# A change to a kernel

A Trainium2 kernel in raw Bass. Each change is traced through the code before it is run; then its result is given, and at the end why.

## The inputs

From the reference program:

~~~python
kernel_name = 'mk_flamingo_gated_d1_seqx_r2_437b8b'
~~~

The reference program's inputs, by name, type and shape:

~~~text
x: float32 [8, 1024, 512]
ctx_768: float32 [8, 1024, 384]
g_xattn: float32 [1]
g_ffn: float32 [1]
L0_xattn_Wq: float32 [512, 512]
L0_xattn_Wk: float32 [384, 512]
L0_xattn_Wv: float32 [384, 512]
L0_xattn_Wo: float32 [512, 512]
L0_xattn_bo: float32 [512]
L0_ffn_Wq: float32 [512, 512]
L0_ffn_bq: float32 [512]
L0_ffn_Wk: float32 [512, 512]
L0_ffn_bk: float32 [512]
L0_ffn_Wv: float32 [512, 512]
L0_ffn_bv: float32 [512]
L0_ffn_Wp: float32 [512, 512]
L0_ffn_bp: float32 [512]
L0_ffn_Wr: float32 [15, 512]
L0_ffn_br: float32 [15]
L0_ffn_Ws: float32 [2, 512]
L0_ffn_bs: float32 [2]
L0_ffn_temperature: float32 [16, 1, 1]
L0_ffn_query_embedding: float32 [16, 1, 32]
~~~

## The kernel

This version passes the check below. Parts that the changes do not touch are left out, as marked.

~~~python
from contextlib import ExitStack
import concourse.bass as bass
from concourse import mybir
F32 = mybir.dt.float32
F32R = mybir.dt.float32r
ACT = mybir.ActivationFunctionType
ALU = mybir.AluOpType
AX = mybir.AxisListType
B, N, DM, DC = 8, 1024, 512, 384
P = 128
TT = N // P
HALF = N // 2
NG = DM // P
STEPS = 2 * TT
EPS = 1e-5
NE = 15
GC = 18
SH = 16
TOPK = 3
class Phase:
    def __init__(self, ffn):
        self.ffn = ffn
        self.D = 32 if ffn else 64
        self.G = P // self.D
        self.PAIRS = self.G // 2
        self.KC = (DM if ffn else DC) // P
        self.W = 4 if ffn else 0
        self.SCALE = float(self.D) ** -0.5
        self.SLOTS = 2 if ffn else 4
        self.MROW = 96 if ffn else 64
        self.NP = 10 if ffn else 8
        self.ADDER = ["dve", "pool", "pool", "pool"] if ffn else ["pool", "dve"]
        self.MX0 = 2
        self.SUM = 32 if ffn else 64
    def q_copies(self):
        return [("hi", 0, 0), ("lo", 32, 0), ("hi", 64, 0)] if self.ffn else [("hi", 0, 0), ("lo", 64, 0), ("hi", 0, 1)]
    def k_copies(self):
        return [("hi", 0, 1), ("hi", 32, 1), ("lo", 64, 1)] if self.ffn else [("hi", 0, 2), ("hi", 64, 2), ("lo", 0, 3)]
    def max_operands(self):
        return (0, 1, 96) if self.ffn else (0, 2, 128)
    def score_passes(self):
        return [(1, 0)] if self.ffn else [(2, 0), (3, 1)]
    def m_stack(self):
        return 0 if self.ffn else 1
    def one_stack(self):
        return 1 if self.ffn else 3
def maxima(ph, g):
    return [("mx", g, e, t, j) for e in range(ph.G) for t in range(TT) for j in range(2)]
def chunks(ph, kind):
    return ph.KC if kind == "pk" else NG
def projected(ph, g, kind):
    s = []
    for n in range(2):
        s += [(kind, g, n, c) for c in range(chunks(ph, kind))]
        if kind == "pk":
            s += [("pkl", g, n)]
        elif ph.ffn:
            s += [("ss", g, n), ("s2", g, n), ("s3", g, n)]
        else:
            s += [("pql", g, n)]
    return s
def normalised(ph):
    s = [] if ph.ffn else [("xl", 0), ("cx", 0), ("xl", 1), ("cx", 1)]
    for n in range(2):
        s += [("xl", 2 + n), ("ln", n), ("l2", n)]
        for k in range(NG):
            s += [("tr", n, k), ("trl", n, k)]
    return s
def spread(slots, items, first, last):
    for i, it in enumerate(items):
        slots[first + i * (last - first) // len(items)].append(it)
def schedule(ph, this, following):
    if not this:
        s = [("wl", 0)] + normalised(ph) + projected(ph, 0, "pq") + projected(ph, 0, "pk")
        return s + [("sd", 0), ("wl", 1)] + maxima(ph, 0) + [("nm", 0), ("mt", 0), ("ml", 0), ("md", 0)]
    s = [("wv", 0)]
    slots = [[] for _ in range(TT)]
    spread(slots, projected(ph, 1, "pq") + projected(ph, 1, "pk"), 0, TT - 1)
    for t in range(TT):
        s += slots[t] + [("vp", t)]
    s += [("wo", 0), ("sd", 1), ("wl", 2)]
    per = ph.G + 1
    tail = []
    s += [("S", 0, e) for e in range(ph.G)]
    for g in range(NG):
        slots = [[] for _ in range(per * STEPS)]
        if g + 1 < NG:
            spread(slots, maxima(ph, g + 1), ph.MX0 * per, (STEPS - 2) * per - 1)
            slots[(STEPS - 2) * per] += [("nm", g + 1), ("mt", g + 1), ("ml", g + 1), ("md", g + 1)]
        if g + 2 < NG:
            spread(slots, projected(ph, g + 2, "pq") + projected(ph, g + 2, "pk"), 5 * per, (STEPS - 1) * per)
            slots[-1] += [("wl", (g + 3) % NG)] if g + 3 < NG or following else []
        elif g == 2 and following:
            spread(slots, normalised(ph), 1 * per, (STEPS - 1) * per)
        elif g == 3 and following:
            spread(slots, projected(ph, 0, "pq") + projected(ph, 0, "pk"), 0, 6 * per)
            slots[6 * per] += [("sd", 0), ("wl", 1)]
            m = maxima(ph, 0)
            now = len(m) * 3 // 4
            spread(slots, m[:now], 8 * per, STEPS * per)
            tail = m[now:] + [("nm", 0), ("mt", 0), ("ml", 0), ("md", 0)]
        for st in range(STEPS):
            T = g * STEPS + st
            for e in range(ph.G):
                if T + 1 < NG * STEPS:
                    s += [("S", T + 1, e)]
                s += slots[st * per + e]
            h = T // TT - 1
            s += [("ad", T), ("PV", T)]
            behind = slots[st * per + ph.G]
            if T % TT == 0 and h >= 0:
                s += [("sm", h // 2, h % 2)] + behind[:1] + [("ev", h // 2, h % 2)] + behind[1:]
            else:
                s += behind
        if g + 2 < NG:
            s += [("sd", g + 2)]
    s += [("xr", 0)] + tail[:len(tail) // 2] + [("sm", NG - 1, 1), ("ev", NG - 1, 1)] + tail[len(tail) // 2:]
    if ph.ffn:
        for t in range(TT):
            s += [("hs", t, 0), ("gt", t)]
        s += [("gm", 0)]
    for t in range(TT):
        s += [("hs", t, 1), ("xb", t), ("op", t)]
    return s
class Order:
    def __init__(self, ph, items):
        self.items = items
        self.pos = {it: i for i, it in enumerate(items)}
        assert len(self.pos) == len(items)
        lower = {"tr": "trl", "pk": "pkl", "ss": "s2", "mt": "ml", "sm": "ev"}
        if not ph.ffn:
            lower["pq"] = "pql"
        by_act = ("pq",) if ph.ffn else ("vp",)
        self.bank, self.before, self.full, self.first, emptied = {}, {}, {}, {}, {}
        last, used = [None] * 3, [-3, -2, -1]
        for at, it in enumerate(items):
            kind = it[0]
            if kind not in ("tr", "pq", "pk", "ss", "vp", "mx", "mt", "sm", "gt", "op"):
                continue
            unit = self.unit(it)
            if unit not in self.bank:
                ring = {"mx": (0, 1), "sm": (0, 1), "mt": (0, 1), "vp": (0, 1), "op": (0, 1, 2)}.get(kind, (2,))
                b = min(ring, key=lambda x: used[x])
                self.bank[unit], self.before[unit], self.first[unit] = b, last[b], at
                last[b] = unit
            used[self.bank[unit]] = at
            if (kind in ("pq", "pk") and it[3] < chunks(ph, kind) - 1) or (kind == "gt" and it[1] < TT - 1):
                continue
            self.full[unit] = len(self.full) + 1
            emptied[("gm", 0) if kind == "gt" else (lower[kind],) + unit[1:] if kind in lower else it] = unit
        counts = {"act": 0, "dve": 0}
        self.drained = {}
        where = {}
        for at, it in enumerate(items):
            if it in emptied:
                engine = "act" if it[0] in by_act else "dve"
                counts[engine] += 1
                self.drained[emptied[it]] = (engine, counts[engine])
                where[emptied[it]] = at
        for unit, prior in self.before.items():
            assert prior is None or where[prior] < self.first[unit]
    @staticmethod
    def unit(it):
        return ("gt",) if it[0] == "gt" else it[:3] if it[0] in ("pq", "pk") else it
    def nth(self, it, by, same=lambda x: True):
        if it not in self.pos or self.pos[it] > self.pos[by]:
            return 0
        return [x for x in self.items if x[0] == it[0] and same(x)].index(it) + 1
    def so_far(self, kind, by, same=lambda x: True):
        return sum(1 for x in self.items[:self.pos[by]] if x[0] == kind and same(x))
def split_weights(nc, weights, w_split):
    with ExitStack() as ctx:
        sb = lambda name, shape, dt: ctx.enter_context(nc.sbuf_tensor(name, shape, dt))
        sem = lambda name: ctx.enter_context(nc.semaphore(name))
        raw = sb("w_raw", [P, NG, DM], F32)
        hi = sb("w_hi", [P, NG, DM], F32R)
        lo = sb("w_lo", [P, NG, DM], F32R)
        raw_in, hi_ok, lo_ok, out_ok = sem("w_raw_in"), sem("w_hi_ok"), sem("w_lo_ok"), sem("w_out_ok")
        with nc.Fori(0, 8) as w:
            with nc.Block() as block:
                @block.sync
                def _(sp):
                    sp.dma_start(raw[:], weights[bass.ds(w, 1)].rearrange("a (k p) c -> p (a k) c", p=P)).then_inc(raw_in, 16)
                    sp.wait_ge(lo_ok, 1)
                    for part, src in enumerate((hi, lo)):
                        for g in range(NG):
                            sp.dma_start(w_split[bass.ds(w, 1), part, g].rearrange("a p k c -> p (a k) c"),
                                         src[:, :, g * P:(g + 1) * P].bitcast(F32)).then_inc(out_ok, 16)
                    sp.wait_ge(out_ok, 2 * NG * 16)
                @block.scalar
                def _(act):
                    act.wait_ge(raw_in, 16)
                    act.activation(hi[:], raw[:], ACT.Copy).then_inc(hi_ok, 1)
                @block.vector
                def _(dve):
                    dve.wait_ge(raw_in, 16)
                    dve.wait_ge(hi_ok, 1)
                    dve.tensor_tensor(lo[:], raw[:], hi[:].bitcast(F32), ALU.subtract).then_inc(lo_ok, 1)
            for s in (raw_in, hi_ok, lo_ok, out_ok):
                nc.sync.sem_clear(s)
            nc.all_engine_barrier()
def attention_phase(nc, ph, x_in, ctxT, w_split, bias_row, gate_scalar, x_out, small):
    ffn, D, G, KC = ph.ffn, ph.D, ph.G, ph.KC
    NCOPY = 6 * 16
    HALVES = 2 * NG
    pre = "f_" if ffn else "x_"
    with ExitStack() as ctx:
        sb = lambda name, shape, dt=F32: ctx.enter_context(nc.sbuf_tensor(pre + name, shape, dt))
        made = []
        def sem(name, cleared=True):
            s = ctx.enter_context(nc.semaphore(pre + name))
            if cleared:
                made.append(s)
            return s
        xs = sb("xs", [P, TT // 2, DM])
        raw = xs[:].rearrange("p (t a) d -> p t (a d)", a=2)
# ... lines 217 to 225 left out
        stack = sb("stack", [P, 2, G * ph.SLOTS, N], F32R)
        cq = {h: sb(f"cq_{h}", [P, N], F32R) for h in ("hi", "lo")}
        ck = {h: sb(f"ck_{h}", [P, N], F32R) for h in ("hi", "lo")}
# ... lines 229 to 231 left out
        NACC = 2 * G
# ... lines 233 to 258 left out
            gm = sb("gm", [P, TT, 2])
            top = sb("top", [P, TT, 8])
            g1 = sb("g1", [P, 4, TT])
            sw = sb("sw", [P, TT, 2])
            sc = sb("sc", [P, TT])
        acc = ctx.enter_context(nc.psum_tensor(pre + "acc", [P, 2, HALF], F32))
        scores = ctx.enter_context(nc.psum_tensor(pre + "scores", [P, 3, HALF], F32))
        aux = ctx.enter_context(nc.psum_tensor(pre + "aux", [P, 3, HALF], F32))
        def split_slot(t):
            c = cq if t % 4 < 2 else ck
            return [c[half][:, t % 2 * HALF:(t % 2 + 1) * HALF].rearrange("p (g c) -> p g c", g=NG) for half in ("hi", "lo")]
        def splits(t, r):
            return t + 1 + (TT * r if ffn else 0)
        def outputs(t):
            first = t // (TT // 2)
            pieces = vh[:, 0:HALVES, :].rearrange("p (g n) c -> p g n c", n=2)
            return pieces[:, :, first, t % (TT // 2) * P:(t % (TT // 2) + 1) * P]
        def exp_buffer(T, e):
            if T % TT == 0:
                return added[:, (T // TT % 2) * G + e, :], None
            m = (T - T // TT - 1) * G + e
            prior = None
            if m >= ph.NP:
                s, head = divmod(m - ph.NP, G)
                prior = (s + s // (TT - 1) + 1, head)
            return probs[:, m % ph.NP, :], prior
        def adds(T, e):
            mine = [h for h in range(G) if ph.ADDER[h] == ph.ADDER[e]]
            return (T - T // TT - 1) * len(mine) + mine.index(e) + 1
        c_in, c_ms, c_act, c_dve = (sem(n, False) for n in ("c_in", "c_ms", "c_act", "c_dve"))
        c_abs = sem("c_abs", False)
        n_const = 2 + (2 + 3 + 1 + G if ffn else 0)
        with nc.Block() as block:
            @block.sync
            def _(sp):
                sp.dma_start(tg[:], gate_scalar.partition_broadcast(P)).then_inc(c_in, 16)
                sp.dma_start(bo[:], bias_row.partition_broadcast(P)).then_inc(c_in, 16)
                if ffn:
                    sp.dma_start(bv[:], small["bv"].partition_broadcast(P)).then_inc(c_in, 16)
                    sp.dma_start(bg[:], small["bg"].partition_broadcast(P)).then_inc(c_in, 16)
                    for dst, name in ((bq, "bq"), (bk, "bk"), (emb, "emb")):
                        sp.dma_start(dst[:], small[name]).then_inc(c_in, 16)
                    sp.dma_start(wg[:], small["wg"].rearrange("(k p) c -> p k c", p=P)).then_inc(c_in, 16)
                    for e in range(G):
                        sp.dma_start(tau[e * D:(e + 1) * D, :], small["temp"][e].partition_broadcast(D)).then_inc(c_in, 16)
            @block.gpsimd
            def _(pool):
                pool.memset(ident[:], 0.0).then_inc(c_ms, 1)
                pool.memset(ones[:], 1.0).then_inc(c_ms, 1)
                pool.wait_ge(c_ms, 2)
                pool.affine_select(out=ident[:], in_=ident[:], compare_op=ALU.not_equal, fill=1.0, base=0,
                                   pattern=[[-1, P]], channel_multiplier=1).then_inc(c_ms, 1)
            @block.vector
            def _(dve):
                done = [0]
                def link(ins):
                    done[0] += 1
                    ins.then_inc(c_dve, 1)
                    dve.wait_ge(c_dve, done[0])
                for par in range(2):
                    for e in range(G):
                        for slot in (ph.m_stack(), ph.one_stack()):
                            link(dve.memset(stack[ph.MROW:P, par, e * ph.SLOTS + slot, :].bitcast(F32), 0.0))
                        link(dve.memset(stack[ph.MROW:ph.MROW + 1, par, e * ph.SLOTS + ph.one_stack(), :].bitcast(F32), 1.0))
                if ffn:
                    link(dve.memset(blk[:], 0.0))
                    for e in range(G):
                        link(dve.memset(blk[e * D:(e + 1) * D, e * D:(e + 1) * D], 1.0))
                dve.wait_ge(c_act, 1)
                link(dve.tensor_scalar(bo[:], bo[:], tg[:, 0:1], None, ALU.mult))
                if ffn:
                    link(dve.tensor_scalar(tmp[:, 0], tau[:], -1.0, None, ALU.mult))
                    dve.tensor_tensor(tmp[:, 0], tau[:], tmp[:, 0], ALU.min).then_inc(c_abs, 1)
                    dve.wait_ge(c_act, 3)
                    link(dve.tensor_scalar(tau[:], tau[:], 0.0, None, ALU.max))
                    link(dve.tensor_tensor(tau[:], tau[:], tmp[:, 2], ALU.add))
                    link(dve.tensor_tensor(et[:], emb[:], tau[:], ALU.mult))
                    link(dve.tensor_copy(wg_hi[:], wg[:]))
                    link(dve.tensor_tensor(wg_lo[:], wg[:], wg_hi[:].bitcast(F32), ALU.subtract))
            @block.scalar
            def _(act):
                act.wait_ge(c_in, 16 * n_const)
                act.activation(tg[:], tg[:], ACT.Tanh).then_inc(c_act, 1)
                act.preload_act_table_set("natural_log_exp_and_others")
                if ffn:
                    act.wait_ge(c_abs, 1)
                    act.activation(tmp[:, 1], tmp[:, 0], ACT.Exp).then_inc(c_act, 1)
                    act.wait_ge(c_act, 2)
                    act.activation(tmp[:, 2], tmp[:, 1], ACT.Ln, bias=1.0).then_inc(c_act, 1)
        xs_loaded = [sem(f"xs_loaded{i}") for i in range(4)]
        x_again = [sem(f"x_again{i}") for i in range(TT)]
# ... lines 350 to 355 left out
        rstd_in, rstd_ok = sem("rstd_in"), sem("rstd_ok")
        aux_full = sem("aux_full")
        emptied = {"act": sem("emptied_by_act"), "dve": sem("emptied_by_dve")}
        hi_ok = sem("hi_ok")
        sq_ok, y_ok, qn_ok, qs_ok, qlo_ok = (sem(n) for n in ("sq_ok", "y_ok", "qn_ok", "qs_ok", "qlo_ok"))
        nm_ok = sem("nm_ok")
        scored, probs_ok, weighed = sem("scored"), sem("probs_ok"), sem("weighed")
        added_ok = {"dve": sem("added_by_dve"), "pool": sem("added_by_pool")}
        rinv_ok, out_ok = sem("rinv_ok"), sem("out_ok")
        h_hi_ok, h_lo_ok, biased = sem("h_hi_ok"), sem("h_lo_ok"), sem("biased")
        gated = sem("gated")
        gates_in, gates_exp = sem("gates_in"), sem("gates_exp")
        act_chain, dve_chain = sem("act_chain"), sem("dve_chain")
        def turn(sched, x_this, out_this, x_next, ctx_next):
            o = Order(ph, sched)
            MAKES_HI = ("tr", "pk") if ffn else ("tr", "pk", "pq")
            hi_units = [u for u in o.full if u[0] in MAKES_HI]
            q_units = [u for u in o.full if u[0] == "pq"]
            ends = lambda it: it[0] not in ("pq", "pk") or it[3] == chunks(ph, it[0]) - 1
            mine = lambda g: lambda x: x[1] % 2 == g % 2
            def wait_full(eng, unit):
                eng.wait_ge(aux_full, o.full[unit])
            def wait_emptied(eng, unit):
                who, n = o.drained[unit]
                eng.wait_ge(emptied[who], n)
            def wait_stacked(eng, g, e, by):
                n = o.nth(("sd", g), by, mine(g))
                if n:
                    eng.wait_ge(stacked[g % 2][e], NCOPY * n)
            def wait_copies_left(eng, by):
                before = [x for x in sched[:o.pos[by]] if x[0] == "sd"]
                if before:
                    for e in range(G):
                        wait_stacked(eng, before[-1][1], e, by)
            with nc.Block() as block:
                @block.sync
                def _(sp):
                    for it in sched:
# ... lines 394 to 407 left out
                        elif kind == "wl":
# ... lines 409 to 411 left out
                            for what in range(2):
                                for part in range(2):
                                    sp.dma_start(wqk[:, what, part].bitcast(F32), w_split[ph.W + what, part, g]).then_inc(w_loaded, 16)
                        elif kind in ("wv", "wo"):
                            if kind == "wo":
# ... lines 417 to 420 left out
                        elif kind == "sd":
# ... lines 422 to 424 left out
                            if ffn:
                                sp.wait_ge(qlo_ok, q_units.index(("pq", g, 1)) + 1)
                            else:
                                wait_emptied(sp, ("pq", g, 1))
                            wait_emptied(sp, ("pk", g, 1))
                            for e in range(G):
                                for src, copies in ((cq, ph.q_copies()), (ck, ph.k_copies())):
# ... lines 432 to 445 left out
                        elif kind == "op":
# ... lines 447 to 449 left out
                            if t < TT // 2:
                                sp.wait_ge(stored[t], 16)
                                sp.dma_start(xs[:, t, :], x_this.rearrange("a (t p) d -> p (a t) d", p=P)[:, t + TT // 2, :]).then_inc(x_again[t + TT // 2], 16)
                    sp.wait_ge(w_loaded, 64 * sum(x[0] == "wl" for x in sched))
                    for i in range(2):
                        rows = sum(x[0] == "md" and x[1] % 2 == i for x in sched)
                        if rows:
                            sp.wait_ge(m_stacked[i], G * 16 * rows)
                    if x_this is not None:
                        for t in range(TT // 2, TT):
                            sp.wait_ge(stored[t], 16)
                def add(eng, name, T):
                    for e in range(G):
                        if ph.ADDER[e] != name:
                            continue
                        onto, _ = exp_buffer(T - T % TT, e)
                        eng.wait_ge(probs_ok, T * G + e + 1)
                        if T % TT == 1:
                            eng.wait_ge(weighed, T)
                        else:
                            eng.wait_ge(added_ok[name], adds(T - 1, e))
                        eng.tensor_tensor(onto, onto, exp_buffer(T, e)[0], ALU.add).then_inc(added_ok[name], 1)
                @block.gpsimd
                def _(pool):
                    for it in sched:
                        kind = it[0]
                        if kind == "cx":
                            for k in range(2 * it[1], min(2 * it[1] + 2, KC)):
                                pool.wait_ge(ctx_hi_ok, k + 1)
                                pool.tensor_tensor(kv_lo[:, k, :], raw[:, k % 2, :], kv_hi[:, k, :].bitcast(F32), ALU.subtract).then_inc(ctx_lo_ok, 1)
                        elif kind == "s3":
                            _, g, n = it
                            pool.wait_ge(qs_ok, 2 * q_units.index(("pq", g, n)) + 2)
                            q = slice(n * HALF, (n + 1) * HALF)
                            pool.tensor_tensor(cq["lo"][:, q], qy[:, n], cq["hi"][:, q].bitcast(F32), ALU.subtract).then_inc(qlo_ok, 1)
                        elif kind == "ad" and it[1] % TT:
                            add(pool, "pool", it[1])
                        elif kind == "hs":
                            t = it[1]
                            hi, lo = split_slot(t)
                            pool.wait_ge(h_hi_ok, splits(t, it[2]))
                            pool.tensor_tensor(lo, outputs(t), hi.bitcast(F32), ALU.subtract).then_inc(h_lo_ok, 1)
                        elif kind == "xb":
                            t = it[1]
                            pool.wait_ge(x_again[t], 16)
                            pool.tensor_tensor(xs[:, t % (TT // 2), :], xs[:, t % (TT // 2), :], bo[:], ALU.add).then_inc(biased, 1)
                @block.tensor
                def _(pe):
                    def bank(it):
                        unit = o.unit(it)
                        if o.before[unit] and o.first[unit] == o.pos[it]:
                            wait_emptied(pe, o.before[unit])
                        return aux[:, o.bank[unit], :]
                    def product(out, lhs, rhs, tiles, whole):
                        for k in tiles:
                            for i, (a, c) in enumerate(((0, 0), (0, 1), (1, 0))):
                                ins = pe.matmul(out, lhs(a, k), rhs(c, k), start=k == 0 and i == 0, stop=k == whole - 1 and i == 2)
                        return ins
                    xT, kvT = (xT_hi, xT_lo), (kv_hi, kv_lo)
                    def wait_source(keys):
                        if keys and not ffn:
                            if made_context:
                                pe.wait_ge(ctx_lo_ok, KC)
                        elif made_x:
                            wait_emptied(pe, ("tr", 1, NG - 1))
                    made_context = made_x = False
                    for it in sched:
# ... lines 517 to 519 left out
                        elif kind == "tr":
                            _, n, k = it
                            made_x = (n, k) == (1, NG - 1)
                            pe.wait_ge(normed, n + 1)
                            out = bank(it)
                            for i in range(TT // 2):
                                ins = pe.transpose(out[:, i * P:(i + 1) * P], xs[:, i, k * P:(k + 1) * P], ident[:])
                            ins.then_inc(aux_full, 1)
                        elif kind in ("pq", "pk"):
                            _, g, n, c0 = it
                            what = int(kind == "pk")
                            if c0 == 0:
                                loads = o.nth(("wl", g), it)
                                if loads:
                                    pe.wait_ge(w_loaded, 64 * loads)
                                wait_source(what)
                            src = kvT if what else xT
# ... lines 537 to 559 left out
                        elif kind == "mt":
                            g = it[1]
                            out = bank(it)
                            pe.wait_ge(nm_ok, o.nth(("nm", g), it))
                            pe.transpose(out[0:G * TT, 0:P], nm[:], ident[:]).then_inc(aux_full, 1)
                        elif kind == "S":
                            _, T, e = it
                            g, s = divmod(T, STEPS)
                            n, jt = divmod(s, TT)
                            if s == 0 and e == 0 and o.nth(("md", g), it, mine(g)):
                                pe.wait_ge(m_stacked[g % 2], G * 16 * o.nth(("md", g), it, mine(g)))
                            u = T * G + e
                            if u >= 3:
                                pe.wait_ge(probs_ok, u - 2)
                            passes = ph.score_passes()
                            for a, (ks, qs) in enumerate(passes):
# ... lines 576 to 579 left out
                        elif kind == "PV":
                            T = it[1]
                            h, jt = divmod(T, TT)
                            g = h // 2
                            pe.wait_ge(probs_ok, (T + 1) * G)
                            if T == 0:
                                wait_emptied(pe, ("vp", TT - 1))
                            if jt == 0 and h >= 2:
                                pe.wait_ge(out_ok, h - 1)
                            for e in range(G):
                                ins = pe.matmul(acc[e * D:(e + 1) * D, h % 2, :], v[:, g, jt * P + e * D:jt * P + (e + 1) * D],
                                                exp_buffer(T, e)[0], start=jt == 0, stop=jt == TT - 1)
                            ins.then_inc(weighed, 1)
                        elif kind == "sm":
# ... lines 594 to 596 left out
                            for name in ("dve", "pool"):
                                top_head = max(e for e in range(G) if ph.ADDER[e] == name)
                                pe.wait_ge(added_ok[name], adds(h * TT + TT - 1, top_head))
                            for e in range(G):
                                ins = pe.matmul(out[e * D:(e + 1) * D, :], ones[:], added[:, h % 2 * G + e, :], start=True, stop=True)
                            ins.then_inc(aux_full, 1)
                        elif kind == "gt":
                            t = it[1]
                            out = bank(it)
                            hi_lo = split_slot(t)
                            pe.wait_ge(h_lo_ok, splits(t, 0))
                            ins = product(out[:, t * GC:(t + 1) * GC], lambda a, k: hi_lo[a][:, k, :], lambda c, k: (wg_hi, wg_lo)[c][:, k, :], range(NG), NG)
                            ins.then_inc(gated if t < TT - 1 else aux_full, 1)
                        elif kind == "op":
                            t = it[1]
                            out = bank(it)
                            hi_lo = split_slot(t)
                            pe.wait_ge(wo_loaded, 32)
                            pe.wait_ge(h_lo_ok, splits(t, 1))
                            product(out, lambda a, k: hi_lo[a][:, k, :], lambda c, k: wvo[:, c, k].rearrange("p g c -> p (g c)"),
                                    range(NG), NG).then_inc(aux_full, 1)
                @block.scalar
                def _(act):
                    chain = [0]
                    def link(ins):
                        chain[0] += 1
                        ins.then_inc(act_chain, 1)
                        act.wait_ge(act_chain, chain[0])
                    def full(unit):
                        wait_full(act, unit)
                        return aux[:, o.bank[unit], :]
                    for it in sched:
                        kind = it[0]
                        if kind == "cx":
                            act.wait_ge(xs_loaded[it[1]], 16)
                            if it[1] == 0 and ("pk", NG - 1, 1) in o.full:
                                wait_full(act, ("pk", NG - 1, 1))
                            for k in range(2 * it[1], min(2 * it[1] + 2, KC)):
                                act.activation(kv_hi[:, k, :], raw[:, k % 2, :], ACT.Copy).then_inc(ctx_hi_ok, 1)
                        elif kind == "ln":
                            n = it[1]
# ... lines 638 to 641 left out
                        elif kind == "tr":
                            _, n, k = it
                            act.activation(xT_hi[:, k, n * HALF:(n + 1) * HALF], full(it), ACT.Copy).then_inc(hi_ok, 1)
                        elif kind in MAKES_HI and ends(it):
                            _, g, n, _ = it
# ... lines 647 to 650 left out
                            if ffn:
                                act.activation(dst, src, ACT.Identity, bias=bk[:, g:g + 1]).then_inc(hi_ok, 1)
                            else:
                                act.activation(dst, src, ACT.Copy).then_inc(hi_ok, 1)
                        elif kind == "pq" and ends(it):
                            _, g, n, _ = it
# ... lines 657 to 722 left out
                def _(dve):
                    chain = [0]
                    def link(ins):
                        chain[0] += 1
                        ins.then_inc(dve_chain, 1)
                        dve.wait_ge(dve_chain, chain[0])
                    def full(unit):
                        wait_full(dve, unit)
                        return aux[:, o.bank[unit], :]
                    def newton(y, x, y2, out):
                        link(dve.scalar_tensor_tensor(y2, y2, -0.5, x, ALU.mult, ALU.mult))
                        return dve.scalar_tensor_tensor(out, y2, 1.5, y, ALU.add, ALU.mult)
                    for it in sched:
# ... lines 736 to 758 left out
                        elif kind == "trl":
# ... lines 760 to 762 left out
                            q = slice(n * HALF, (n + 1) * HALF)
                            dve.wait_ge(hi_ok, hi_units.index(unit) + 1)
                            dve.tensor_tensor(xT_lo[:, k, q], src, xT_hi[:, k, q].bitcast(F32), ALU.subtract).then_inc(emptied["dve"], 1)
                        elif kind in ("pkl", "pql"):
                            _, g, n = it
# ... lines 768 to 770 left out
                            c = cq if kind == "pql" else ck
                            dve.wait_ge(hi_ok, hi_units.index(unit) + 1)
                            if ffn:
                                ins = dve.scalar_tensor_tensor(c["lo"][:, q], src, bk[:, g:g + 1], c["hi"][:, q].bitcast(F32), ALU.add, ALU.subtract)
                            else:
                                ins = dve.tensor_tensor(c["lo"][:, q], src, c["hi"][:, q].bitcast(F32), ALU.subtract)
                            ins.then_inc(emptied["dve"], 1)
                        elif kind == "s2":
# ... lines 779 to 782 left out
                            dve.wait_ge(y_ok, i + 1)
                            wait_emptied(dve, ("pq", g, n))
                            dve.scalar_tensor_tensor(sq[:, n], sq[:, n], -0.5, src, ALU.mult, ALU.mult).then_inc(emptied["dve"], 1)
                            wait_emptied(dve, unit)
# ... lines 787 to 801 left out
                        elif kind == "ml":
                            g = it[1]
                            src = full(("mt", g))
                            before = [x[1] for x in sched[:o.pos[it]] if x[0] == "md"]
                            if before:
                                dve.wait_ge(m_stacked[before[-1] % 2], G * 16 * o.nth(("md", before[-1]), it, mine(before[-1])))
                            dve.tensor_copy(mrow[:], src[0:G * TT, 0:P]).then_inc(emptied["dve"], 1)
                        elif kind == "ad" and it[1] % TT:
                            add(dve, "dve", it[1])
                        elif kind == "ev":
                            _, g, n = it
                            h = 2 * g + n
                            src = full(("sm", g, n))
                            dve.wait_ge(rinv_ok, h + 1)
                            dve.scalar_tensor_tensor(vh[:, h, :], src, -1.0, rn[:], ALU.mult, ALU.mult).then_inc(emptied["dve"], 1)
                            wait_emptied(dve, ("sm", g, n))
                            link(dve.scalar_tensor_tensor(rn[:], vh[:, h, :], 2.0, rn[:], ALU.add, ALU.mult))
                            dve.tensor_tensor(vh[:, h, :], acc[:, h % 2, :], rn[:], ALU.mult).then_inc(out_ok, 1)
                        elif kind == "gm":
                            src = full(("gt",))
                            for t in range(TT):
                                ins = dve.tensor_tensor(lg[:, t, :], src[:, t * GC:(t + 1) * GC], bg[:], ALU.add)
                            ins.then_inc(emptied["dve"], 1)
                            wait_emptied(dve, ("gt",))
                            dve.tensor_reduce(gm[:, :, 0], lg[:, :, 0:NE], axis=AX.X, op=ALU.max)
                            link(dve.tensor_reduce(gm[:, :, 1], lg[:, :, SH:SH + 2], axis=AX.X, op=ALU.max))
                            dve.tensor_tensor(lg[:, :, 0:NE], lg[:, :, 0:NE], gm[:, :, 0:1].to_broadcast([P, TT, NE]), ALU.subtract)
                            dve.tensor_tensor(lg[:, :, SH:SH + 2], lg[:, :, SH:SH + 2], gm[:, :, 1:2].to_broadcast([P, TT, 2]), ALU.subtract).then_inc(gates_in, 1)
                            dve.wait_ge(gates_exp, 1)
                            for t in range(TT):
# ... lines 832 to 844 left out
                        elif kind == "op":
                            t = it[1]
                            src = full(it)
                            dve.wait_ge(biased, t + 1)
                            by = sc[:, t:t + 1] if ffn else tg[:, 0:1]
                            x = xs[:, t % (TT // 2), :]
                            dve.scalar_tensor_tensor(x, src, by, x, ALU.mult, ALU.add).then_inc(emptied["dve"], 1)
            for s in made:
                nc.sync.sem_clear(s)
            nc.all_engine_barrier()
        one = lambda a, i: None if a is None else a[i:i + 1]
        turn(schedule(ph, False, True), None, None, one(x_in, 0), one(ctxT, 0))
        x_later, ctx_later = x_in[1:B], None if ctxT is None else ctxT[1:B]
        with nc.Fori(0, B - 1) as b:
            at = bass.ds(b, 1)
            turn(schedule(ph, True, True), x_in[at], x_out[at], x_later[at], None if ctxT is None else ctx_later[at])
        turn(schedule(ph, True, False), x_in[B - 1:B], x_out[B - 1:B], None, None)
        for s in (c_in, c_ms, c_act, c_dve, c_abs):
            nc.sync.sem_clear(s)
        nc.all_engine_barrier()
def build(nc, x, ctxT, weights, g_xattn, g_ffn, xattn_bo, bq, bk, bv, bp, wg, bg, temp, emb, out):
    w_split = nc.dram_tensor("w_split", [8, 2, NG, P, NG, P], F32).ap()
    x1 = nc.dram_tensor("x_after_xattn", [B, N, DM], F32).ap()
    split_weights(nc, weights, w_split)
    attention_phase(nc, Phase(False), x, ctxT, w_split, xattn_bo, g_xattn, x1, {})
    attention_phase(nc, Phase(True), x1, None, w_split, bp, g_ffn, out,
                    dict(bq=bq, bk=bk, bv=bv, wg=wg, bg=bg, temp=temp, emb=emb))
def kernel(**inputs):
# ... lines 873 to 893 left out
    for name, arr in arrays.items():
        arr = np.ascontiguousarray(arr)
        feed[f"in_{name}"] = arr
        args.append(nc.dram_tensor(f"in_{name}", arr.shape, mybir.dt.from_np(arr.dtype), kind="ExternalInput").ap())
    out = nc.dram_tensor("out", [B, N, DM], F32, kind="ExternalOutput").ap()
# ... lines 899 to 901 left out
~~~

## The check

Each version is built for the chip and then run in the instruction-level simulator with its race detector on. The run must end, and the outputs must be finite and agree with the reference within bounds. A version can fail by a data race, a semaphore race, a deadlock, NaN or inf, wrong values, a read of memory that it has not written, or a refusal by the build. The simulator fills memory that was never written with NaN and refuses most reads of bytes that still belong to an earlier tile.

## Change 1, to the kernel above

~~~diff
--- before.py
+++ after.py
@@ -60,18 +60,23 @@
             s += [("pql", g, n)]
     return s
 def normalised(ph):
-    s = [] if ph.ffn else [("xl", 0), ("cx", 0), ("xl", 1), ("cx", 1)]
+    gap = lambda n: [None] * n
+    s = [("xl", 2)] if ph.ffn else [("xl", 0)] + gap(4) + [("cx", 0)] + gap(3) + [("xl", 1)] + gap(5) + [("cx", 1)] + gap(2) + [("xl", 2)]
+    s += gap(5)
     for n in range(2):
-        s += [("xl", 2 + n), ("ln", n), ("l2", n)]
+        s += [("ln", n), None, None, ("l2", n), None]
         for k in range(NG):
             s += [("tr", n, k), ("trl", n, k)]
+        if n == 0:
+            s += [("xl", 3)] + gap(5)
     return s
 def spread(slots, items, first, last):
     for i, it in enumerate(items):
-        slots[first + i * (last - first) // len(items)].append(it)
+        if it:
+            slots[first + i * (last - first) // len(items)].append(it)
 def schedule(ph, this, following):
     if not this:
-        s = [("wl", 0)] + normalised(ph) + projected(ph, 0, "pq") + projected(ph, 0, "pk")
+        s = [("wl", 0)] + [it for it in normalised(ph) if it] + projected(ph, 0, "pq") + projected(ph, 0, "pk")
         return s + [("sd", 0), ("wl", 1)] + maxima(ph, 0) + [("nm", 0), ("mt", 0), ("ml", 0), ("md", 0)]
     s = [("wv", 0)]
     slots = [[] for _ in range(TT)]
@@ -91,7 +96,7 @@
             spread(slots, projected(ph, g + 2, "pq") + projected(ph, g + 2, "pk"), 5 * per, (STEPS - 1) * per)
             slots[-1] += [("wl", (g + 3) % NG)] if g + 3 < NG or following else []
         elif g == 2 and following:
-            spread(slots, normalised(ph), 1 * per, (STEPS - 1) * per)
+            spread(slots, normalised(ph), 0, (STEPS - 1) * per)
         elif g == 3 and following:
             spread(slots, projected(ph, 0, "pq") + projected(ph, 0, "pk"), 0, 6 * per)
             slots[6 * per] += [("sd", 0), ("wl", 1)]
@@ -114,13 +119,27 @@
                 s += behind
         if g + 2 < NG:
             s += [("sd", g + 2)]
-    s += [("xr", 0)] + tail[:len(tail) // 2] + [("sm", NG - 1, 1), ("ev", NG - 1, 1)] + tail[len(tail) // 2:]
+    first, second = range(TT // 2), range(TT // 2, TT)
+    last_sum = [("sm", NG - 1, 1), ("ev", NG - 1, 1)]
+    share = -(-len(tail) // (TT + 2))
+    some = lambda: [tail.pop(0) for _ in range(min(share, len(tail)))]
+    s += [("xr", 0)]
     if ph.ffn:
+        for part in (first, second):
+            for t in part:
+                s += [("hs", t, 0)] + some() + [("gt", t)]
+            if part == first:
+                s += some() + last_sum + some()
+        s += tail + [("hs", t, 1) for t in first] + [("gm", 0)]
         for t in range(TT):
-            s += [("hs", t, 0), ("gt", t)]
-        s += [("gm", 0)]
-    for t in range(TT):
-        s += [("hs", t, 1), ("xb", t), ("op", t)]
+            s += [("xb", t), ("op", t)] + ([("hs", t + 4, 1)] if t + 4 < TT else [])
+    else:
+        for part in (first, second):
+            for t in part:
+                s += [("hs", t, 1)] + some() + [("xb", t), ("op", t)]
+            if part == first:
+                s += some() + last_sum + some()
+        s += tail
     return s
 class Order:
     def __init__(self, ph, items):
@@ -169,34 +188,43 @@
     def so_far(self, kind, by, same=lambda x: True):
         return sum(1 for x in self.items[:self.pos[by]] if x[0] == kind and same(x))
 def split_weights(nc, weights, w_split):
+    GROUP = 4
     with ExitStack() as ctx:
         sb = lambda name, shape, dt: ctx.enter_context(nc.sbuf_tensor(name, shape, dt))
         sem = lambda name: ctx.enter_context(nc.semaphore(name))
-        raw = sb("w_raw", [P, NG, DM], F32)
-        hi = sb("w_hi", [P, NG, DM], F32R)
-        lo = sb("w_lo", [P, NG, DM], F32R)
-        raw_in, hi_ok, lo_ok, out_ok = sem("w_raw_in"), sem("w_hi_ok"), sem("w_lo_ok"), sem("w_out_ok")
-        with nc.Fori(0, 8) as w:
+        raw = sb("w_raw", [P, GROUP, NG, DM], F32)
+        hi = sb("w_hi", [P, GROUP, NG, DM], F32R)
+        lo = sb("w_lo", [P, GROUP, NG, DM], F32R)
+        raw_in = [sem(f"w_raw_in{i}") for i in range(GROUP)]
+        hi_ok, lo_ok, out_ok = sem("w_hi_ok"), sem("w_lo_ok"), sem("w_out_ok")
+        source = weights.rearrange("(a i) (k p) c -> p a i k c", i=GROUP, p=P)
+        target = w_split.rearrange("(a i) h g p k c -> p a i h g (k c)", i=GROUP)
+        with nc.Fori(0, 8 // GROUP) as turn:
+            at = bass.ds(turn, 1)
             with nc.Block() as block:
                 @block.sync
                 def _(sp):
-                    sp.dma_start(raw[:], weights[bass.ds(w, 1)].rearrange("a (k p) c -> p (a k) c", p=P)).then_inc(raw_in, 16)
-                    sp.wait_ge(lo_ok, 1)
-                    for part, src in enumerate((hi, lo)):
-                        for g in range(NG):
-                            sp.dma_start(w_split[bass.ds(w, 1), part, g].rearrange("a p k c -> p (a k) c"),
-                                         src[:, :, g * P:(g + 1) * P].bitcast(F32)).then_inc(out_ok, 16)
-                    sp.wait_ge(out_ok, 2 * NG * 16)
+                    for i in range(GROUP):
+                        sp.dma_start(raw[:, i], source[:, at, i].rearrange("p a k c -> p (a k) c")).then_inc(raw_in[i], 16)
+                    for i in range(GROUP):
+                        for part, (src, ok) in enumerate(((hi, hi_ok), (lo, lo_ok))):
+                            sp.wait_ge(ok, i + 1)
+                            for g in range(NG):
+                                sp.dma_start(target[:, at, i, part, g].rearrange("p a (k c) -> p (a k) c", k=NG),
+                                             src[:, i, :, g * P:(g + 1) * P].bitcast(F32)).then_inc(out_ok, 16)
+                    sp.wait_ge(out_ok, GROUP * 2 * NG * 16)
                 @block.scalar
                 def _(act):
-                    act.wait_ge(raw_in, 16)
-                    act.activation(hi[:], raw[:], ACT.Copy).then_inc(hi_ok, 1)
+                    for i in range(GROUP):
+                        act.wait_ge(raw_in[i], 16)
+                        act.activation(hi[:, i], raw[:, i], ACT.Copy).then_inc(hi_ok, 1)
                 @block.vector
                 def _(dve):
-                    dve.wait_ge(raw_in, 16)
-                    dve.wait_ge(hi_ok, 1)
-                    dve.tensor_tensor(lo[:], raw[:], hi[:].bitcast(F32), ALU.subtract).then_inc(lo_ok, 1)
-            for s in (raw_in, hi_ok, lo_ok, out_ok):
+                    for i in range(GROUP):
+                        dve.wait_ge(raw_in[i], 16)
+                        dve.wait_ge(hi_ok, i + 1)
+                        dve.tensor_tensor(lo[:, i], raw[:, i], hi[:, i].bitcast(F32), ALU.subtract).then_inc(lo_ok, 1)
+            for s in raw_in + [hi_ok, lo_ok, out_ok]:
                 nc.sync.sem_clear(s)
             nc.all_engine_barrier()
 def attention_phase(nc, ph, x_in, ctxT, w_split, bias_row, gate_scalar, x_out, small):
@@ -267,8 +295,6 @@
         def split_slot(t):
             c = cq if t % 4 < 2 else ck
             return [c[half][:, t % 2 * HALF:(t % 2 + 1) * HALF].rearrange("p (g c) -> p g c", g=NG) for half in ("hi", "lo")]
-        def splits(t, r):
-            return t + 1 + (TT * r if ffn else 0)
         def outputs(t):
             first = t // (TT // 2)
             pieces = vh[:, 0:HALVES, :].rearrange("p (g n) c -> p g n c", n=2)
@@ -286,8 +312,13 @@
             mine = [h for h in range(G) if ph.ADDER[h] == ph.ADDER[e]]
             return (T - T // TT - 1) * len(mine) + mine.index(e) + 1
         c_in, c_ms, c_act, c_dve = (sem(n, False) for n in ("c_in", "c_ms", "c_act", "c_dve"))
-        c_abs = sem("c_abs", False)
+        c_abs, c_pool = sem("c_abs", False), sem("c_pool", False)
         n_const = 2 + (2 + 3 + 1 + G if ffn else 0)
+        def clear_stacks(eng, link, par):
+            for e in range(G):
+                for slot in (ph.m_stack(), ph.one_stack()):
+                    link(eng.memset(stack[ph.MROW:P, par, e * ph.SLOTS + slot, :].bitcast(F32), 0.0))
+                link(eng.memset(stack[ph.MROW:ph.MROW + 1, par, e * ph.SLOTS + ph.one_stack(), :].bitcast(F32), 1.0))
         with nc.Block() as block:
             @block.sync
             def _(sp):
@@ -308,6 +339,13 @@
                 pool.wait_ge(c_ms, 2)
                 pool.affine_select(out=ident[:], in_=ident[:], compare_op=ALU.not_equal, fill=1.0, base=0,
                                    pattern=[[-1, P]], channel_multiplier=1).then_inc(c_ms, 1)
+                pool.wait_ge(c_ms, 3)
+                done = [0]
+                def link(ins):
+                    done[0] += 1
+                    ins.then_inc(c_pool, 1)
+                    pool.wait_ge(c_pool, done[0])
+                clear_stacks(pool, link, 1)
             @block.vector
             def _(dve):
                 done = [0]
@@ -315,11 +353,7 @@
                     done[0] += 1
                     ins.then_inc(c_dve, 1)
                     dve.wait_ge(c_dve, done[0])
-                for par in range(2):
-                    for e in range(G):
-                        for slot in (ph.m_stack(), ph.one_stack()):
-                            link(dve.memset(stack[ph.MROW:P, par, e * ph.SLOTS + slot, :].bitcast(F32), 0.0))
-                        link(dve.memset(stack[ph.MROW:ph.MROW + 1, par, e * ph.SLOTS + ph.one_stack(), :].bitcast(F32), 1.0))
+                clear_stacks(dve, link, 0)
                 if ffn:
                     link(dve.memset(blk[:], 0.0))
                     for e in range(G):
@@ -362,7 +396,7 @@
         scored, probs_ok, weighed = sem("scored"), sem("probs_ok"), sem("weighed")
         added_ok = {"dve": sem("added_by_dve"), "pool": sem("added_by_pool")}
         rinv_ok, out_ok = sem("rinv_ok"), sem("out_ok")
-        h_hi_ok, h_lo_ok, biased = sem("h_hi_ok"), sem("h_lo_ok"), sem("biased")
+        h_hi_ok, h_lo_ok, biased = sem("h_hi_ok"), [sem("h_lo_for_gates"), sem("h_lo_for_output")], sem("biased")
         gated = sem("gated")
         gates_in, gates_exp = sem("gates_in"), sem("gates_exp")
         act_chain, dve_chain = sem("act_chain"), sem("dve_chain")
@@ -469,6 +503,10 @@
                         else:
                             eng.wait_ge(added_ok[name], adds(T - 1, e))
                         eng.tensor_tensor(onto, onto, exp_buffer(T, e)[0], ALU.add).then_inc(added_ok[name], 1)
+                def split_lo(eng, t, r):
+                    hi, lo = split_slot(t)
+                    eng.wait_ge(h_hi_ok, t + 1 + (TT * r if ffn else 0))
+                    eng.tensor_tensor(lo, outputs(t), hi.bitcast(F32), ALU.subtract).then_inc(h_lo_ok[r], 1)
                 @block.gpsimd
                 def _(pool):
                     for it in sched:
@@ -484,11 +522,8 @@
                             pool.tensor_tensor(cq["lo"][:, q], qy[:, n], cq["hi"][:, q].bitcast(F32), ALU.subtract).then_inc(qlo_ok, 1)
                         elif kind == "ad" and it[1] % TT:
                             add(pool, "pool", it[1])
-                        elif kind == "hs":
-                            t = it[1]
-                            hi, lo = split_slot(t)
-                            pool.wait_ge(h_hi_ok, splits(t, it[2]))
-                            pool.tensor_tensor(lo, outputs(t), hi.bitcast(F32), ALU.subtract).then_inc(h_lo_ok, 1)
+                        elif kind == "hs" and it[2] == 0:
+                            split_lo(pool, it[1], 0)
                         elif kind == "xb":
                             t = it[1]
                             pool.wait_ge(x_again[t], 16)
@@ -604,7 +639,7 @@
                             t = it[1]
                             out = bank(it)
                             hi_lo = split_slot(t)
-                            pe.wait_ge(h_lo_ok, splits(t, 0))
+                            pe.wait_ge(h_lo_ok[0], t + 1)
                             ins = product(out[:, t * GC:(t + 1) * GC], lambda a, k: hi_lo[a][:, k, :], lambda c, k: (wg_hi, wg_lo)[c][:, k, :], range(NG), NG)
                             ins.then_inc(gated if t < TT - 1 else aux_full, 1)
                         elif kind == "op":
@@ -612,7 +647,7 @@
                             out = bank(it)
                             hi_lo = split_slot(t)
                             pe.wait_ge(wo_loaded, 32)
-                            pe.wait_ge(h_lo_ok, splits(t, 1))
+                            pe.wait_ge(h_lo_ok[1], t + 1)
                             product(out, lambda a, k: hi_lo[a][:, k, :], lambda c, k: wvo[:, c, k].rearrange("p g c -> p (g c)"),
                                     range(NG), NG).then_inc(aux_full, 1)
                 @block.scalar
@@ -808,6 +843,8 @@
                             dve.tensor_copy(mrow[:], src[0:G * TT, 0:P]).then_inc(emptied["dve"], 1)
                         elif kind == "ad" and it[1] % TT:
                             add(dve, "dve", it[1])
+                        elif kind == "hs" and it[2] == 1:
+                            split_lo(dve, it[1], 1)
                         elif kind == "ev":
                             _, g, n = it
                             h = 2 * g + n
@@ -859,7 +896,7 @@
             at = bass.ds(b, 1)
             turn(schedule(ph, True, True), x_in[at], x_out[at], x_later[at], None if ctxT is None else ctx_later[at])
         turn(schedule(ph, True, False), x_in[B - 1:B], x_out[B - 1:B], None, None)
-        for s in (c_in, c_ms, c_act, c_dve, c_abs):
+        for s in (c_in, c_ms, c_act, c_dve, c_abs, c_pool):
             nc.sync.sem_clear(s)
         nc.all_engine_barrier()
 def build(nc, x, ctxT, weights, g_xattn, g_ffn, xattn_bo, bq, bk, bv, bp, wg, bg, temp, emb, out):
~~~

### Trace

1. Hunks in order.
- `normalised`: adds `None` gaps and keeps `("xl", 3)` behind the n=0 transposes; touches `xs`, `xs_loaded`.
- `spread` and the first-turn `schedule`: drop `None`.
- g==2 `spread` starts at slot 0 instead of `per`.
- Tail of `schedule`: `hs`, `gt`, `xb`, `op` for t=0..3 move ahead of `("sm",3,1), ("ev",3,1)`; `tail` is interleaved; touches `vh`, `cq`, `ck`, `xs`, `aux` banks.
- `split_weights`: four weights per trip, `raw/hi/lo` four times larger, `raw_in[i]`.
- `splits` deleted.
- `c_pool`, `clear_stacks`: parity 1 of `stack` is set on GpSimd, parity 0 on VectorE.
- `h_lo_ok` becomes two semaphores, by round r.
- `split_lo`: r=0 on GpSimd, r=1 on VectorE; the PE waits become `h_lo_ok[r] >= t + 1`.
- `c_pool` joins the final clears.

2. `split_weights` runs first. Space: 4·4·512·4 = 32768 bytes per tensor, 96 KiB for three, under 224 KiB, freed on exit. Each load has its own `raw_in[i]` at 16. `hi_ok` and `lo_ok` count 1..4 from one engine each. SP waits `hi_ok >= i+1` before the hi stores and `lo_ok >= i+1` before the lo stores. `sp.wait_ge(out_ok, GROUP * 2 * NG * 16)` is 32 DMAs × 16 = 512, the full count, so no partial value is trusted. Index: `(a i)` with i=4 gives weight 4a+i on both sides; `target` regroups `(k c)` with k=NG into [p,4,128], matching `src[:, i, :, g*P:(g+1)*P]`. The clears follow SP's last wait, which sits behind every lo result, and each lo result behind its hi. This hunk closes.

3. Is the deleted `splits` still named? The diff replaces three uses: Pool `hs`, PE `gt`, PE `op`. The ScalarE branches (lines 657 to 722), which include the `hs` copy that increments `h_hi_ok`, are left out and carry no hunk. Whether they name `splits` or `h_lo_ok` cannot be read, and no guess is made.

4. GpSimd `clear_stacks`. `stack` is SBUF, legal for GpSimd. Partitions are 64..127 or 96..127, viewed as F32. The 1.0 row at `ph.MROW` overwrites bytes that the previous zero memset wrote; `link` waits on `c_pool` after each memset. The Trainium skill ("GPSIMD Engine Reference") warns that consecutive Pool instructions do not order the cores. VectorE writes only `par` 0, Pool only `par` 1: disjoint bytes. The last `pool.wait_ge(c_pool, done[0])` holds Pool until the last memset completes, inside the same block whose end already separates `ident` from the first `turn`.

5. `normalised`. Order for cross-attention: xl0, cx0, xl1, cx1, xl2, ln0, l2 0, tr/trl(0,0..3), xl3, ln1. Before: the same sequence, since xl3 already followed trl(0,3). Only spacing differs. List length is 2+7+2+7+1+5+13+6+13 = 56 (5 for the `xl`/`cx` items besides gaps: 1+4+1+3+1+5+1+2+1 = 19, +5+13+6+13 = 56), spread over slots 0..44 (per = 3). xl0 now falls in slot 0 of g=2, after `("S", T+1, 0)`. Does ScalarE's `wait_full(act, ("pk", NG - 1, 1))` at cx0 still point backward? pk(3,1) is spread in g=1, before slot 0 of g=2; it does. The SP waits of `xl` are left out.

6. Shares of `tail`. Cross-attention: 32 maxima, 24 spread, tail 8+4 = 12, share = ceil(12/10) = 2. t=0..3 pop 8; the two `some()` round `last_sum` pop nm, mt and then ml, md. FFN: 64 maxima, tail 16+4 = 20, share 2: first part 8, round the sum 4, second part 8: t=4,5 finish the maxima, t=6 pops nm, mt, t=7 pops ml, md. `[("hs", t, 0)] + some()` evaluates in order, so `tail` keeps its order. Last turn: empty tail, share 0.

7. The `Order` assert `where[prior] < self.first[unit]`. Cross-attention: mx and op are emptied at their own position. nm, mt, sm(3,1), ev, ml: mt and sm share ring (0,1); mt takes the less recently used bank and marks it, sm takes the other, whose prior is an mx or op already emptied. After ml, op(4) takes bank 2 or a drained one. FFN: `("gt",)` holds bank 2 from gt0 until gm; between them only mx, sm, mt appear, all ring (0,1). mt is followed by gt6, hs7, ml, with no allocation between. op0 comes after gm. The assert holds.

8. Does `hs` for t<4 read `vh` that is not finished? `outputs(t)` takes `first = t // 4`, so t<4 reads pieces h = 0,2,4,6. ev(3,0) writes h=6 and is scheduled at T=56, before the tail. h=7 comes from ev(3,1), placed before t=4. On VectorE, `split_lo` reads `outputs(t)` after `h_hi_ok`, raised by ScalarE's copy of the same piece; ScalarE's `out_ok` wait is left out. If it asks for all 8, hs0 would block ahead of sm(3,1); the printed lines do not show it.

9. Semaphore counts. `h_hi_ok` wait is `t + 1 + (TT * r if ffn else 0)`. FFN schedule order of `hs`: (0..7,0), (0..3,1), then (4..7,1) after op0..3; ScalarE increments 1..16 in that order, matching. Cross-attention: 1..8. `h_lo_ok[0]` is raised only by Pool (1..8), `h_lo_ok[1]` only by VectorE (1..8); each has a single incrementer. Both pass through `sem`, so both are in `made` and cleared.

10. Reuse of split slots. Slot t%4: cq0, cq1, ck0, ck1. VectorE's lo write for hs(t+4,1) overwrites what op(t) read. On VectorE the `op` branch does `full(it)` for op(t) earlier in its stream in both phases (FFN: `("op", t)` then `("hs", t+4, 1)`), so the write follows PE's completion. FFN hs(0..3,1) overwrite what gt4..7 read, and come before gm's `full(("gt",))`; VectorE is ordered through `h_hi_ok`, as Pool was, and ScalarE's guard is in the left-out lines. `cq`/`ck` as sources of `("sd", 0)`: hs0 now precedes the tail maxima, but in cross-attention earlier maxima in g=3 already need the stacked copies of both heads, and scores after them reach `probs_ok`.

11. Deadlock on VectorE from the new wait. Cross-attention stream: hs(t,1), mx, mx, op(t). PE's op(t) waits `h_lo_ok[1]`, raised earlier in VectorE's stream; PE's mx waits on drains scheduled earlier. FFN: hs(0..3,1) precede gm and need only gt4..7, which need Pool's hs(·,0). `xb`(4) waits `x_again[4]`, issued by SP at op(0) after `stored[0]`, backward. op(0..3) now precede sm(3,1) on PE and need `wo_loaded` and `biased`, from `wo` and `xr`, both earlier. Every printed wait points to the same or an earlier schedule item.

12. Operands of VectorE `split_lo`: out F32R in SBUF, inputs `vh` and `hi.bitcast(F32)`, both starting at partition 0, so the two-quadrant hang of the Trainium skill ("VectorE: DVE Perf Modes") does not apply. `vh` was written by VectorE itself in `ev`; the read is fenced by `h_hi_ok`.

13. Weighing. No printed line gives a certain fault. The riskiest new access is `hs` reading `vh` and overwriting `cq`/`ck` ahead of sm(3,1); `first = t // (TT // 2)` confines it to finished even halves, and `full(it)` in `op` orders the VectorE overwrite. The residual risk lies in ScalarE's left-out `hs` waits. The forecast is a pass.

Verdict before the run: it passes the check (chance of passing: 66 in 100).

### Result

The version passed the check.

## Why change 1 passed

A near version failed with a data race:

~~~text
RaceCondition: Serialization hazard (Pool instruction with Q7 core 4 writing SBUF partitions 64-79 then Pool instruction with Q7 core 0 writing SBUF partitions 64-79): the earlier instruction is Pool instruction #8 and engine Pool is only synchronized with Pool instructions through #6 when the current instruction issues; two Q7 cores both reading, or both writing, the same 16 SBUF partitions at the same time can corrupt data and hang the Pool engine (seen on trn2 hardware). Make the Pool engine wait for the earlier instruction's completion before it issues the current one.
Earlier instruction:
[cut]
~~~

From that version to this one:

~~~diff
--- before.py
+++ after.py
@@ -340,4 +340,5 @@
                 pool.affine_select(out=ident[:], in_=ident[:], compare_op=ALU.not_equal, fill=1.0, base=0,
                                    pattern=[[-1, P]], channel_multiplier=1).then_inc(c_ms, 1)
+                pool.wait_ge(c_ms, 3)
                 done = [0]
                 def link(ins):
~~~

The likeliest break was the new GpSimd work, `clear_stacks(pool, link, 1)`, which follows `pool.affine_select(out=ident[:], ...)`. That instruction covers all 128 partitions from partition 0, so core 4 writes partitions 64-79. In the cross-attention phase `MROW` is 64, and the first memset writes `stack[ph.MROW:P, par, ...]`. Cores count from the operand's start partition, so core 0 writes 64-79 there.

The deciding rule comes from the message: two Q7 cores writing the same 16 partitions at once "can corrupt data and hang the Pool engine". The wording names partitions, not tensors, so `ident` and `stack` being disjoint does not help. The Trainium skill ("GPSIMD Engine Reference") states that consecutive Pool instructions do not order the cores.

`link` waits only after each memset, so it does not fence the first one. `pool.wait_ge(c_ms, 3)` does: the two memsets raise `c_ms` to 2, and only the completion of `affine_select` makes it 3. The near version lacks that line and fails. The earlier instruction's text is cut, but the one added line orders only `affine_select` before the first memset, and the two cores in the message (4, then 0, on partitions 64-79) match that pair. In the original kernel `affine_select` was Pool's last instruction in that block, and VectorE cleared both parities. The hazard is real on trn2; the simulator pass settles nothing about the chip.

The trace in hindsight. The pass was reached without the deciding line. Step 4 checked `link` between the memsets and closed on disjoint bytes against VectorE, but never examined `affine_select` before the first memset or quoted `pool.wait_ge(c_ms, 3)`; step 13 ranked the `hs` reads as riskiest.

Step 5's "2+7+2+7+1+5+13+6+13 = 56" adds up, but its first five parts (2+7+2+7+1 = 19) match no items of the list; the count 19+5+13+6+13 = 56 given beside it is right. Steps 1 and 11 place `op` for t=0..3 ahead of `("sm", 3, 1)` without naming the phase; that holds only in cross-attention, since in the FFN phase every `xb` and `op` follows `("gm", 0)`.

Steps 3, 5, 8 and 10 rested on left-out lines. The result settles those doubts in the simulator: no stale `splits`, no block at `out_ok`, no reported race on the split slots.

To carry over. When work is moved onto GpSimd, check each new Pool instruction against the earlier Pool instructions that Pool is not yet synchronized with, including an old one on another tensor. If both read or both write, their start partitions differ and their partitions overlap, a wait that covers the earlier instruction's completion, or an explicit drain, must stand between them.
